# A change to a kernel

A Trainium2 kernel in raw Bass. Each change is traced through the code before it is run; then its result is given, and at the end why.

## The inputs

From the reference program:

~~~python
kernel_name = 'mk_macaron_d1_jaxref_r8_d86179'
_drawn_inputs = setup_inputs
def setup_inputs(seed: int=0):
    np.random.seed(seed)
    _w = jnp.asarray
    def _L0_attn_setup():
        import jax, jax.numpy as jnp
        import numpy as np
        import math
        D_MODEL, D_C, D_R, NH = (128, 128, 32, 16)
        HD = D_MODEL // NH
        B, T = (2, 256)
        def _rope_tables(T, d_R):
            inv_freq = 1.0 / 10000.0 ** (jnp.arange(0, d_R, 2, dtype=jnp.float32) / d_R)
            t = jnp.arange(T, dtype=jnp.float32)
            freqs = jnp.outer(t, inv_freq)
            return (jnp.cos(freqs), jnp.sin(freqs))
        def _rotary_apply(x, cos, sin):
            d = x.shape[-1]
            x1, x2 = (x[..., :d // 2], x[..., d // 2:])
            return jnp.concatenate([x1 * cos - x2 * sin, x2 * cos + x1 * sin], axis=-1)
        key = jax.random.key(seed)
        ks = jax.random.split(key, 8)
        s = lambda fan_in: 1.0 / math.sqrt(fan_in)
        return {'x': jax.random.normal(ks[0], (B, T, D_MODEL), jnp.float32), 'W_kv_down': jax.random.normal(ks[1], (D_MODEL, D_C), jnp.float32) * s(D_MODEL), 'W_k_up': jax.random.normal(ks[2], (D_C, D_MODEL), jnp.float32) * s(D_C), 'W_v_up': jax.random.normal(ks[3], (D_C, D_MODEL), jnp.float32) * s(D_C), 'W_q': jax.random.normal(ks[4], (D_MODEL, D_MODEL), jnp.float32) * s(D_MODEL), 'W_q_rope': jax.random.normal(ks[5], (D_MODEL, D_R), jnp.float32) * s(D_MODEL), 'W_k_rope': jax.random.normal(ks[6], (D_C, D_R), jnp.float32) * s(D_C), 'W_o': jax.random.normal(ks[7], (D_MODEL, D_MODEL), jnp.float32) * s(D_MODEL)}
    _L0_attn_in = _L0_attn_setup()
    def _L0_ffn_setup():
        import jax, jax.numpy as jnp
        import numpy as np
        TOP_K = 8
        NUM_EXPERTS = 32
        CAPACITY = 128
        key = jax.random.key(seed)
        k1, k2, k3, k4 = jax.random.split(key, 4)
        B, S, H, E, F = (2, 128, 128, NUM_EXPERTS, 96)
        return {'hidden_states': jax.random.normal(k1, (B, S, H), dtype=jnp.float32), 'gate_weight': jax.random.normal(k2, (E, H), dtype=jnp.float32) * 0.02, 'gate_up_proj': jax.random.normal(k3, (E, 2 * F, H), dtype=jnp.float32) * 0.02, 'down_proj': jax.random.normal(k4, (E, H, F), dtype=jnp.float32) * 0.02}
    _L0_ffn_in = _L0_ffn_setup()
    _d = {'L0_attn_x': _L0_attn_in['x'], 'L0_attn_W_kv_down': _L0_attn_in['W_kv_down'], 'L0_attn_W_k_up': _L0_attn_in['W_k_up'], 'L0_attn_W_v_up': _L0_attn_in['W_v_up'], 'L0_attn_W_q': _L0_attn_in['W_q'], 'L0_attn_W_q_rope': _L0_attn_in['W_q_rope'], 'L0_attn_W_k_rope': _L0_attn_in['W_k_rope'], 'L0_attn_W_o': _L0_attn_in['W_o'], 'L0_ffn_gate_weight': _L0_ffn_in['gate_weight'], 'L0_ffn_gate_up_proj': _L0_ffn_in['gate_up_proj'], 'L0_ffn_down_proj': _L0_ffn_in['down_proj']}
    _x0 = _d['L0_attn_x']
    _d['L0_attn_x'] = jax.random.normal(jax.random.fold_in(jax.random.key(seed), 1), (2, 1024, 128), dtype=_x0.dtype)
    del _x0
    return _d
def setup_inputs(seed=0):
    import zlib
    import numpy as np
    out = dict(_drawn_inputs(seed))
    spreads = {}
    factors = {'L0_ffn_gate_weight': 8.0, 'L0_ffn_gate_up_proj': 8.0, 'L0_ffn_down_proj': 8.0}
    for name, (base, spread) in spreads.items():
        noise = np.random.default_rng([zlib.crc32(name.encode()), seed]).standard_normal(out[name].shape)
        drawn = base * np.exp(spread * noise) if base else spread * noise
        out[name] = jnp.asarray(drawn.astype(out[name].dtype))
    for name, factor in factors.items():
        out[name] = (out[name] * factor).astype(out[name].dtype)
    return out
~~~

## The kernel

This version passes the check below. Parts that the changes do not touch are left out, as marked.

~~~python
from contextlib import ExitStack
import numpy as np
import concourse.bass as bass
from concourse import mybir
F32 = mybir.dt.float32
F32R = mybir.dt.float32r
BF16 = mybir.dt.bfloat16
ALU = mybir.AluOpType
ACT = mybir.ActivationFunctionType
AX = mybir.AxisListType
P = 128
B, T, D = 2, 1024, 128
N = B * T
NT = N // P
TB = T // P
NH, HD, DR = 16, 8, 32
E, F, TOPK, CAP = 32, 96, 8, 128
CE = 4
NCH = E // CE
BANK = 512
NPAIR = NH // 2
# ... lines 22 to 24 left out
VW = 32
SCALE = 1.0 / float(np.sqrt(HD + DR))
EPS = 1e-5
UNROUTED = 4096.0
MASKED = -1e30
LOWEST = -3e38
TAKEN = -1e38
NG = 4
TG = NT // NG
LEAST = CAP * E // TOPK // P + 1
NEAR = (LEAST + 1) * P
RING = 2
# ... lines 37 to 43 stand in the diff
NS = len(STEPS)
DIAG = [n for n, (j, i) in enumerate(STEPS) if i * P >= j * BANK]
UNITS = []
for jt in range(TB):
    for o in range(0, (jt + 1) * P, BANK):
        w = min(BANK, (jt + 1) * P - o)
        nq = BANK // w if BANK % w == 0 else 1
# ... lines 51 to 72 stand in the diff
ORDER = ((0, 1, 2, 3), YORDER, HORDER)
TORDER = ((0, 1, 2, 3), YORDER, HORDER, HORDER)
WBANK = (6, 7, 2, 3)
LBANK = ((2, 7), (6, 7))
PBANK = ((2, 3), (6, 5))
VALUES = [4 * NC + 2 + 4 * g for g in range(NG)]
NOPES = [(0, 0), (1, 0), (0, 2), (1, 2), (0, 1), (1, 1), (0, 3), (1, 3)]
ASM = [(side, c, h) for side in range(2) for h in range(2) for c in range(N // BANK)]
ASMBANK = ((2, 3, 4, 5), (0, 6, 7, 2), (3, 4, 5, 1), (0, 6, 7, 2))
NB = 6
BYDVE = [3] + [k for k in range(N // BANK, len(ASM)) if k % 4 >= 2]
def asm_outs(k):
    return k + 1 - sum(1 for v in BYDVE if v <= k), sum(1 for v in BYDVE if v <= k)
def build(nc, x_in, w_kv_down, w_k_up, w_v_up, w_q, w_q_rope, w_k_rope, w_o,
# ... lines 87 to 98 left out
    with ctx:
        guT_d = nc.dram_tensor("guT_d", [NCH, P, CE * 2 * F], F32).ap()
        dnT_d = nc.dram_tensor("dnT_d", [NCH, F, CE * D], F32).ap()
        kn_d = nc.dram_tensor("kn_d", [2, NH * HD, N], F32).ap()
        qn_d = nc.dram_tensor("qn_d", [2, NH * HD, N], F32).ap()
        x = sb("x", [P, NT, D])
        xn = sb("xn", [P, NT, D])
        xnT = sb("xnT", [D, N])
        sq = sb("sq", [P, 4, P])
        ident = sq[:, 0, :]
# ... lines 109 to 114 left out
        gate_n = sb("gate_n", [E, D])
        gateT = sb("gateT", [D, E])
# ... lines 117 to 124 left out
        wat = sb("wat", [P, 5, D])
# ... lines 126 to 131 left out
        unit = sb("unit", [P, 1])
# ... lines 133 to 170 left out
        place = [sb(f"place{q}", [P, NEAR], F32R, moe) for q in range(CE)]
# ... lines 172 to 176 left out
        Vst = [sb(f"Vst{p}", [P, NT, 2, VW], F32, att) for p in range(RING)]
        Kst = [[sb(f"Kst{p}{h}", [P, N], F32R, att) for h in range(2)] for p in range(RING)]
        Qst = [[sb(f"Qst{p}{h}", [P, N], F32R, att) for h in range(2)] for p in range(RING)]
        mxh = [sb(f"mxh{o}", [P, 4, TH], F32, att) for o in range(3)]
        mx = sb("mx", [P, 4, TH], F32, att)
        shf = [sb(f"shf{j}", [4 * TH, P], F32R, att) for j in range(HALFQ)]
# ... lines 183 to 197 left out
        probs = [sb(f"probs{p}", [P, 4, BANK], F32, att) for p in range(RING)]
        oS = [sb(f"oS{j}", [P, BANK], F32, att) for j in range(2)]
        att.close()
        attn = xn
        ps = ctx.enter_context(nc.psum_tensor("ps", [P, 8, BANK], F32))
# ... lines 203 to 212 left out
        turned, xnT_ready, logits_done = sem("turned"), sem("xnT_ready"), sem("logits_done")
# ... lines 214 to 230 left out
        nope_stored = [sem(f"nope_stored{u}") for u in range(2 * NC)]
        low_done, lowh_ready, lowl_ready, asm_done, asm_act, asm_dve = (
            sem(n) for n in ("low_done", "lowh_ready", "lowl_ready", "asm_done", "asm_act", "asm_dve"))
        rope_done, ra_ready, rb_ready, rsum_ready, hi_ready, lo_ready = (
            sem(n) for n in ("rope_done", "ra_ready", "rb_ready", "rsum_ready", "hi_ready", "lo_ready"))
        rope_copied, v_done, v_ready, vst_const, vst_ready = (
            sem(n) for n in ("rope_copied", "v_done", "v_ready", "vst_const", "vst_ready"))
        units_stacked, table_const, ones_in = sem("units_stacked"), sem("table_const"), sem("ones_in")
        stage_in = [[sem(f"stage_in{part}{p}") for p in range(RING)] for part in range(2)]
        shift_in = [[sem(f"shift_in{j}{p}") for p in range(RING)] for j in range(HALFQ)]
        mscores_done, mask_const, mx_ready, mx_joined, mx_turned, shf_ready = (
            sem(n) for n in ("mscores_done", "mask_const", "mx_ready", "mx_joined", "mx_turned", "shf_ready"))
        masked = sem("masked")
        scores_done, probs_ready, pv_done, oS_ready, o_turned, oden_ready, attn_ready, wo_done, out_s = (
            sem(n) for n in ("scores_done", "probs_ready", "pv_done", "oS_ready", "o_turned", "oden_ready", "attn_ready",
# ... lines 246 to 252 left out
        def _(e):
            for g in range(NG):
                b, r = g * TG // TB, g * TG % TB
# ... lines 256 to 270 left out
            for n, w in enumerate((w_kv_down, w_k_up, w_v_up, w_q, w_o)):
                e.dma_start(wat[:, n, :], w).then_inc(watt_in, 16)
            e.dma_start(wrope[:, 0, :], w_k_rope).then_inc(watt_in, 16)
            e.dma_start(wrope[:, 1, :], w_q_rope).then_inc(watt_in, 16)
            for c in range(NC):
# ... lines 276 to 281 left out
            for p in range(RING):
                for h in range(2):
                    e.dma_start(raw(Kst[p][h][ROWS:ROWS + 1, :]), onesf[:, :]).then_inc(ones_in, 16)
# ... lines 285 to 291 left out
            def stage_shift(pair, p, j):
                e.wait_ge(shf_ready, 2 * pair + j + 2)
                for h in range(2):
                    e.dma_start(raw(Qst[p][h][ROWS:ROWS + 1, j * B * BANK:(j + 1) * B * BANK]), raw(shf[j][h * B * TH:(h + 1) * B * TH, :])).then_inc(shift_in[j][p], 16)
            def stage_pair(pair, p, part):
                for h in range(2):
                    rows = bass.ds((pair * 2 + h) * HD, HD)
                    cols = slice(part * B * BANK, (part + 1) * B * BANK)
                    mid = ROPE3 + HD
                    e.dma_start(raw(Kst[p][h][mid:ROWS, cols]), kn_d[:, rows, cols]).then_inc(stage_in[part][p], 16)
                    e.dma_start(raw(Qst[p][h][ROPE3:mid + HD, cols]), qn_d[:, rows, cols]).then_inc(stage_in[part][p], 16)
                    e.dma_start(raw(Kst[p][h][ROPE3:mid, cols]), kn_d[0, rows, cols]).then_inc(stage_in[part][p], 16)
                    e.dma_start(raw(Qst[p][h][mid + HD:ROWS, cols]), qn_d[1, rows, cols]).then_inc(stage_in[part][p], 16)
            def pair_step(pair, p, half):
# ... lines 306 to 314 stand in the diff
                if part == 0:
                    stage_shift(0, 0, 0)
                for u in range(part * NC, (part + 1) * NC):
                    e.wait_ge(nope_stored[u], 32)
                stage_pair(1, 1, part)
            stage_shift(0, 0, 1)
            ring_loop(e, pair_step, 0, NPAIR - RING - 1)
            for j in range(HALFQ):
                stage_shift(NPAIR - 1, 1, j)
# ... lines 324 to 327 left out
            for i, g in enumerate(YORDER):
                b, r = g * TG // TB, g * TG % TB
# ... lines 330 to 333 left out
        def _(e):
# ... lines 335 to 340 left out
            e.sem_inc(mx_turned, 1)
            e.sem_inc(attn_ready, 2)
            e.sem_inc(shf_ready, 1)
            e.memset(unit[:, :], 1.0).then_inc(unit_set, 1)
# ... lines 345 to 350 left out
            for part in range(2):
                e.sem_inc(stage_in[part][0], 128)
# ... lines 353 to 369 left out
            half = DR // 2
            e.tensor_copy(wswap[:, :, 0:half], wrope[:, :, half:DR]).then_inc(rope_weights, 1)
            e.tensor_copy(wswap[:, :, half:DR], wrope[:, :, 0:half]).then_inc(rope_weights, 1)
            e.wait_ge(units_stacked, NC)
# ... lines 374 to 383 left out
            for p in range(RING):
                e.memset(Vst[p][:, :, :, HD:VW], 0.0).then_inc(vst_const, 1)
            e.wait_ge(vst_const, RING)
            for p in range(RING):
                e.memset(Vst[p][:, :, :, HD:HD + 1], 1.0).then_inc(vst_const, 1)
            def stage_values(pair, p):
                e.wait_ge(pv_done, NS * (pair + 1))
                e.tensor_copy(Vst[p][:, :, :, 0:HD], V[:, :, bass.ds(pair * 2, 2), :]).then_inc(vst_ready, 1)
            def causal(pair, p):
                for n in DIAG:
                    j, kt = STEPS[n]
                    lo = kt * P - j * BANK
                    for b in range(B):
# ... lines 397 to 403 stand in the diff
                    by_act, by_dve = asm_outs(k)
                    if k in BYDVE:
                        e.wait_ge(asm_dve, by_dve)
                    else:
                        e.wait_ge(asm_act, by_act)
                    st = (Qst, Kst)[side]
                    for to in range(2):
                        e.tensor_copy(st[1][to][0:ROPE3, piece(c)], st[0][0][0:ROPE3, piece(c)]).then_inc(rope_copied, 1)
            for u in range(2 * NC):
# ... lines 413 to 418 left out
            e.wait_ge(v_ready, NG)
            zero = e.to_reg(0.0)
            stage_values(0, 0)
            for pair in range(NPAIR):
                causal(pair, pair % RING)
            e.wait_ge(vst_ready, NPAIR)
            e.wait_ge(wo_done, 1)
            split(1)
        @blk.scalar
        def _(e):
# ... lines 429 to 432 left out
            e.sem_inc(xnT_ready, RING)
            e.wait_ge(unit_set, 1)
            def table_for(f):
                e.activation(spare[:, :], unit[:, :], f)
            table_for(ACT.Sqrt)
# ... lines 438 to 442 left out
            def turned_out(n, i):
                g = TORDER[n][i]
                e.wait_ge(turned, n * NG + i + 1)
                e.activation(xnT[:, g * BANK:(g + 1) * BANK], ps[:, turn_bank(n, i), :], ACT.Copy).then_inc(xnT_ready, 1)
# ... lines 447 to 453 left out
            def first_part(k, i):
# ... lines 455 to 457 left out
                e.activation(xp[:, t, 0, :], xn[:, t, :], ACT.Copy).then_inc(part0, 1)
            def copy_logits(k, i):
                g = ORDER[2 * k][i]
                e.wait_ge(logits_done, k * NG + i + 1)
                e.activation(flat(lg[:, g * TG:(g + 1) * TG, :]), ps[:, LBANK[k][i % RING], g * TG * E:(g + 1) * TG * E], ACT.Copy).then_inc(lg_copied, 1)
            def second_part(k, i):
# ... lines 464 to 466 left out
                e.activation(xp[:, t, 1, :], rem[i][:, :, :], ACT.Copy).then_inc(part1, 1)
            def exps(k):
                e.wait_ge(soft, 2 * (k + 1))
                e.activation(ze[:, :, :], ze[:, :, :], ACT.Exp).then_inc(exp_done, 1)
            def info_high(k):
                e.wait_ge(pr_ready, k + 1)
                e.activation(info[:, 2, :, :], pr[:, :, :], ACT.Copy).then_inc(info_step, 1)
            def info_mid(k):
                e.wait_ge(info_step, 3 * k + 2)
                e.activation(info[:, 3, :, :], wr[:, :, :], ACT.Copy).then_inc(info_step, 1)
            def experts(k):
                def gather_out(c, p):
                    e.wait_ge(gathered, k * NCH + c + 1)
                    e.wait_ge(gu_done, k * NCH + c + 1)
                    e.activation(flat(bufT[p][:, :, :]), ps[:, 0, :], ACT.Copy).then_inc(bufT_ready, 1)
# ... lines 482 to 506 left out
                step(0, 0, first=True)
                ring_loop(e, step, 1, NCH - 2)
                step(NCH - 1, 1, last=True)
                for i, j in enumerate(YORDER):
                    if j >= 1:
                        e.wait_ge(y_closed, k * (NC - 1) + i + 1)
                    else:
                        e.wait_ge(combined, ((k + 1) * NCH + RING) * CE)
                    e.activation(yT[:, j * BANK:(j + 1) * BANK], ps[:, 4 + j, :], ACT.Copy).then_inc(yT_ready, 1)
            def copy_weights(c):
                e.wait_ge(gu_turned, c + 1)
                e.activation(gus[c][:, :, :, :].rearrange("p (g e) s f -> p g (e s f)", g=2), ps[:, 4:6, 0:CE * F], ACT.Copy).then_inc(w_copied, 1)
                e.wait_ge(w_turned, c + 1)
                e.activation(flat(dns[c][:, :, :]), ps[0:F, 6, :], ACT.Copy).then_inc(w_copied, 1)
            root(0, 0)
            e.wait_ge(gate_turned, 1)
            e.activation(gateT[:, :], ps[:, 2, 0:E], ACT.Copy).then_inc(gate_copied, 1)
# ... lines 524 to 530 left out
            table_for(ACT.Exp)
# ... lines 532 to 548 left out
            experts(0)
            e.wait_ge(consts_in, 32)
            for c in range(NC):
                rows = slice(c * DR, (c + 1) * DR)
                e.activation(stacked[rows, :], sq[rows, 0, rows], ACT.Copy).then_inc(units_stacked, 1)
            for g in range(NG):
                root(1, g)
            e.wait_ge(w_stored, 32 * (NCH - RING))
            def compressed(i):
                c = YORDER[i]
# ... lines 559 to 564 stand in the diff
            def rope_high(side):
                e.wait_ge(rsum_ready, side + 1)
                e.activation(rh[side][:, :], ra[side][:, :], ACT.Copy).then_inc(hi_ready, 1)
            def assembled(k):
                side, c, h = ASM[k]
                e.wait_ge(asm_done, k + 1)
                e.activation((Qst, Kst)[side][0][h][0:ROWS, piece(c)], ps[0:ROWS, ASMBANK[k // NC][c], :], ACT.Copy).then_inc(asm_act, 1)
            def nope_whole(u):
                e.wait_ge(nope_done, u + 1)
                if u >= len(nw):
                    e.wait_ge(nl_ready, u - len(nw) + 1)
                e.activation(nw[u % len(nw)][:, :], ps[:, u % NC, :], ACT.Copy).then_inc(nw_ready, 1)
# ... lines 577 to 580 left out
            rope_high(1)
            for k in range(1, len(ASM)):
                if k not in BYDVE:
                    assembled(k)
            for u in range(2 * NC):
                nope_whole(u)
            for g in range(NG):
                e.wait_ge(v_done, g + 1)
                e.activation(V[:, TG * g:TG * (g + 1), :, :].rearrange("p a b c -> p (a b c)"), ps[:, g, :], ACT.Copy).then_inc(v_ready, 1)
# ... lines 590 to 596 stand in the diff
                for n, (j, kt) in enumerate(STEPS):
                    lo = max(0, kt * P - j * BANK)
                    for b in range(B):
                        e.wait_ge(scores_done, pair * 2 * NS + 2 * n + b + 1)
                        if b == 0:
                            e.wait_ge(pv_done, (pair + 2) * NS + n + 1 - RING)
                        e.activation(probs[n % RING][:, 2 * b:2 * b + 2, lo:BANK], ps[:, 2 * b:2 * b + 2, lo:BANK],
# ... lines 604 to 610 stand in the diff
            pair_step(NPAIR - 1, 1, 0)
            table_for(ACT.Sqrt)
            copy_values(NPAIR - 1, 1)
            root(2, 0)
            root(2, 1)
            turned_out(2, 2)
            turned_out(2, 3)
            first_part(1, 0)
            first_part(1, 1)
# ... lines 620 to 624 left out
            table_for(ACT.Exp)
# ... lines 626 to 639 left out
        def _(e):
# ... lines 641 to 645 left out
            def add(n, i):
                if n == 1:
                    e.wait_ge(wo_done, i + 1)
                    g, bank = HORDER[i], WBANK[i]
                else:
                    e.wait_ge(y_turned, (n // 2) * NG + i + 1)
                    g, bank = YORDER[i], i % RING
                e.tensor_tensor(x[:, group(g), :], x[:, group(g), :], ps[:, bank, :].rearrange("p (t d) -> p t d", d=D), ALU.add).then_inc(added, 1)
# ... lines 654 to 668 left out
            def norm(m, i):
# ... lines 670 to 675 left out
                for t in tiles(g):
                    e.tensor_scalar(xn[:, t, :], x[:, t, :], mv[:, t, 0:1], rstd[:, t:t + 1],
                                    ALU.subtract, ALU.mult).then_inc(xn_ready, 1)
# ... lines 679 to 692 left out
            def choice(k, i):
# ... lines 694 to 696 left out
                e.tensor_scalar(rep[:, g, :], rep[:, g, :], TAKEN, UNROUTED, ALU.is_ge, ALU.mult).then_inc(unrouted, 1)
            def pos_of(k, first, last):
                return ps[:, PBANK[k][first > 0], first * TG * E:last * TG * E].rearrange("p (t e) -> p t e", e=E)
            def masked_positions(k, first, last):
                e.wait_ge(unrouted, k * NG + (1 if last == 1 else NG))
                e.wait_ge(pos_done, 2 * k + 1 + (first > 0))
                t = slice(first * TG, last * TG)
                e.tensor_tensor(posm[:, t, :], pos_of(k, first, last), rep[:, t, :], ALU.add).then_inc(posm_ready, 1)
# ... lines 705 to 717 left out
            def weights(k):
# ... lines 719 to 723 left out
                e.scalar_tensor_tensor(out=pr[:, :, :], in0=ze[:, :, 0:E], scalar=0.25, in1=wide_of(rden[:, :]), op0=ALU.mult, op1=ALU.mult).then_inc(pr_ready, 1)
# ... lines 725 to 757 left out
            def half_early():
                for i in range(RING):
                    e.wait_ge(turned, 2 * NG + i + 1)
                    e.tensor_copy(xnT[:, HORDER[i] * BANK:(HORDER[i] + 1) * BANK], ps[:, turn_bank(2, i), :]).then_inc(xnT_ready, 1)
                for i in range(RING):
                    add(1, i)
                for i in range(RING):
                    stat(2, i)
                for i in range(RING):
                    moment(2, i)
                    variance(2, i)
                normalise(NPAIR - 1, 1)
                norm(2, 0)
# ... lines 771 to 807 left out
            def experts(k):
                e.wait_ge(nact_ready, k + 1)
                n = e.value_load(nact[0:1, 0:1], min_val=LEAST, max_val=NT)
                def slots(c, p):
# ... lines 812 to 816 left out
                    e.scalar_tensor_tensor(out=tok[p][:, :], in0=idx[:, :, 1], scalar=float(P), in1=idx[:, :, 0],
                                           op0=ALU.mult, op1=ALU.add).then_inc(slot_step, 1)
# ... lines 819 to 827 left out
                def place_near(c, p):
                    u = k * NCH + c
                    for q in range(CE):
                        e.wait_ge(combined, (u + 1) * CE + q + 1)
                        e.tensor_scalar(place[q][:, :], iota_s[:, 0:NEAR], tok[p][:, q:q + 1], None, ALU.is_equal).then_inc(placed, 1)
                def step(c, p):
# ... lines 834 to 839 left out
                    e.scalar_tensor_tensor(out=flat(ga[:, :, :]), in0=flat(th[:, :, :]), scalar=1.0, in1=ps[0:F, 1, :],
                                           op0=ALU.add, op1=ALU.mult).then_inc(silu_step, 1)
                    e.wait_ge(silu_step, 2 * u + 2)
                    e.tensor_tensor(flat(hT[:, :, :]), flat(ga[:, :, :]), ps[0:F, 2, :], ALU.mult).then_inc(silu_step, 1)
# ... lines 844 to 909 left out
            def rotate(side):
                e.wait_ge(rope_done, side + 1)
                e.tensor_tensor(ra[side][:, :], ps[:, 4 + 2 * side, :], cs[:, 0, :], ALU.mult).then_inc(ra_ready, 1)
                if side:
                    e.wait_ge(rsum_ready, side)
                e.tensor_tensor(rb[:, :], ps[:, 5 + 2 * side, :], cs[:, 1, :], ALU.mult).then_inc(rb_ready, 1)
# ... lines 916 to 924 left out
            e.wait_ge(w_stored, 32 * (NCH - RING))
            e.wait_ge(cs_in, 16 * 2 * NC)
            rotate(0)
            low_rest(0)
            rope_low(0)
            rotate(1)
            low_rest(1)
            rope_low(1)
            for k in BYDVE:
# ... lines 934 to 945 stand in the diff
                        if pair * NU + m >= RING:
                            e.wait_ge(mx_ready, pair * NU + m + 1)
                        e.tensor_tensor_reduce(summed[m % RING][:, 0:w], s, maskf[:, BANK - w:BANK], 1.0, LOWEST,
                                               ALU.add, ALU.max, to).then_inc(mx_ready, 1)
                    else:
                        e.tensor_reduce(to, s.rearrange("p (q k) -> p q k", k=w), AX.X, ALU.max).then_inc(mx_ready, 1)
            def shift(pair, j):
# ... lines 953 to 966 stand in the diff
                for b in range(B):
                    dst = attn[:, b * TB + 4 * j:b * TB + 4 * j + 4, pair * 2 * HD:(pair + 1) * 2 * HD].rearrange("p t (h c) -> p t h c", h=2)
                    ins = e.tensor_tensor(dst, o[:, :, 2 * b:2 * b + 2, 0:HD],
# ... lines 970 to 993 stand in the diff
            experts(1)
            for g in range(NG):
                add(2, g)
        @blk.tensor
        def _(e):
            e.sem_inc(gu_done, RING)
            e.sem_inc(eo_done, RING)
            e.sem_inc(combined, 2 * CE)
            e.sem_inc(mx_ready, RING)
            e.sem_inc(probs_ready, RING)
            e.sem_inc(pv_done, 2 * NS)
            e.sem_inc(oS_ready, 2)
            e.sem_inc(o_turned, 2)
            def idle_work(bank, times):
                for _ in range(times):
                    e.matmul(ps[:, bank, :], zerosb[:, 0:P], zerosb[:, :], start=True, stop=True, skip_group_check=True)
            def turn(n, i, src, idle=0):
                g = TORDER[n][i]
                e.wait_ge(xnT_ready, n * NG + i + 1)
# ... lines 1013 to 1015 left out
                for q in range(TG):
                    ins = e.transpose(ps[:, turn_bank(n, i), q * P:(q + 1) * P], src[:, g * TG + q, :], ident)
# ... lines 1018 to 1025 left out
            def logits(k, i, idle=1):
# ... lines 1027 to 1030 left out
                e.wait_ge(xnT_ready, 3 * k * NG + i + 1 + RING)
                for t in range(g * TG, (g + 1) * TG):
                    ins = e.matmul(ps[:, LBANK[k][i % RING], t * E:(t + 1) * E], xnT[:, t * P:(t + 1) * P], gateT[:, :], start=True, stop=True)
                ins.then_inc(logits_done, 1)
            def turn_weights(c, idle=1):
# ... lines 1036 to 1038 left out
                for q in range(2 * CE):
                    ins = e.transpose(ps[:, 4 + q // CE, (q % CE) * F:(q % CE + 1) * F], wgn[c % WRING][:, q, :], ident[0:F, 0:F])
                ins.then_inc(gu_turned, 1)
                e.wait_ge(w_copied, 2 * c + 2)
                for q in range(CE):
                    ins = e.transpose(ps[0:F, 6, q * D:(q + 1) * D], wdn[c % WRING][:, q, :], ident)
# ... lines 1045 to 1066 left out
            def experts(k):
# ... lines 1068 to 1108 left out
                def turn_sums(i):
                    e.wait_ge(yT_ready, k * NC + i + 1)
# ... lines 1111 to 1205 left out
            e.transpose(ps[:, 2, 0:E], gate_n[:, :], ident[0:E, 0:E]).then_inc(gate_turned, 1)
# ... lines 1207 to 1229 left out
            def compress(i):
                c = YORDER[i]
                e.wait_ge(xnT_ready, NG + i + 1 + RING)
                if i >= RING:
                    e.wait_ge(ckvT_ready, i - 1)
                e.matmul(ps[:, 2 + i % RING, :], wat[:, 0, :], xnT[:, c * BANK:(c + 1) * BANK], start=True, stop=True).then_inc(ckv_done, 1)
# ... lines 1236 to 1249 left out
            def assemble(r):
# ... lines 1251 to 1255 left out
                elif r == 1:
                    e.wait_ge(rsum_ready, 2)
                    e.wait_ge(asm_act, 1)
                elif r == 2:
# ... lines 1260 to 1262 left out
                if r >= 2:
                    by_act, by_dve = asm_outs((r - 1) * NC - 1)
                    e.wait_ge(asm_act, by_act)
                    e.wait_ge(asm_dve, by_dve)
                for table, src, rows in ((choose[:, side, 0, h, :], lh, ROWS), (choose[:, side, 1, h, :], ll, ROWS),
                                         (spread[:, side, 0, :], rh, ROPE3), (spread[:, side, 1, :], rl, ROPE3)):
                    for c in range(NC):
# ... lines 1270 to 1274 left out
            def nope(u):
                side, c = NOPES[u]
                src, w = ((xnT, 3), (ckvT, 1))[side]
                if u >= NC:
                    e.wait_ge(nw_ready, u - NC + 1)
                e.matmul(ps[:, u % NC, :], wat[:, w, :], src[:, c * BANK:(c + 1) * BANK], start=True, stop=True, skip_group_check=True).then_inc(nope_done, 1)
            def values(g):
                e.wait_ge(nw_ready, NC + g + 1)
                for q in range(TG):
                    t = TG * g + q
                    ins = e.matmul(ps[:, g, q * P:(q + 1) * P], ckvT[:, t * P:(t + 1) * P], wat[:, 2, :], start=True, stop=True)
                ins.then_inc(v_done, 1)
            def beside(m):
                if m % 2 == 0 and m // 2 < 2 * NC:
                    nope(m // 2)
                if m in VALUES:
                    values(VALUES.index(m))
            e.wait_ge(xnT_ready, 2 * NG + RING)
            e.wait_ge(ckvT_ready, NC)
            rope(0)
            low(0)
            low(1)
            rope(1)
            for r in range(len(ASM) // NC):
# ... lines 1299 to 1324 stand in the diff
                                 maskQw[:, 2 * P - w:2 * P].unsqueeze(1).broadcast_to([P, nq, w]), start=True, stop=False, skip_group_check=True)
                    for i in range(nq):
                        h, b = (q0 + i) // B, (q0 + i) % B
                        ins = e.matmul(ps[:, bank, i * w:(i + 1) * w], Qst[p][h][0:ROWS, column(b, jt * P):column(b, jt * P) + P],
# ... lines 1329 to 1360 stand in the diff
                    e.wait_ge(probs_ready, pair * 2 * NS + 2 * n + b + 1)
                    for h in range(2):
                        ins = e.matmul(ps[:, 2 * b + h, lo:BANK], Kst[p][h][0:ROWS + 1, column(b, kt * P):column(b, kt * P) + P],
                                       Qst[p][h][0:ROWS + 1, column(b, j * BANK) + lo:column(b, j * BANK) + BANK],
                                       start=True, stop=True, skip_group_check=True)
# ... lines 1366 to 1377 stand in the diff
                    e.wait_ge(probs_ready, pair * 2 * NS + 2 * n + 2 + RING)
# ... lines 1379 to 1411 stand in the diff
                            turn(2, i, attn)
                    if last and n == NS - 2:
# ... lines 1414 to 1423 stand in the diff
            e.wait_ge(attn_ready, 2 * NPAIR + 2)
            for i in range(RING, NG):
                turn(2, i, attn)
            for i in range(RING, NG):
                project_out(i)
            turn(3, 0, xn, 2)
            turn(3, 1, xn, 2)
            logits(1, 0, 1)
            logits(1, 1, 1)
# ... lines 1433 to 1449 left out
    before = (a[:, None] < a[None, :]).astype(np.float32)
# ... lines 1451 to 1462 left out
def kernel(**inputs):
# ... lines 1464 to 1471 left out
    args.append(nc.dram_tensor("out_0", (B, T, D), F32, kind="ExternalOutput").ap())
# ... lines 1473 to 1475 left out
~~~

## The check

Each version is built for the chip and then run in the instruction-level simulator with its race detector on. The run must end, and the outputs must be finite and agree with the reference within bounds. A version can fail by a data race, a semaphore race, a deadlock, NaN or inf, wrong values, a read of memory that it has not written, or a refusal by the build. The simulator fills memory that was never written with NaN and refuses most reads of bytes that still belong to an earlier tile.

## Change 1, to the kernel above

~~~diff
--- before.py
+++ after.py
@@ -37,7 +37,7 @@
 WRING = 4
 STILL = LEAST - 2
 HALFQ = T // BANK
-STEPS = [(0, 0), (0, 1), (1, 0), (0, 2), (1, 1), (0, 3), (1, 2), (1, 3), (1, 7), (1, 6), (1, 5), (1, 4)]
+STEPS = [(0, 0), (0, 1), (0, 2), (0, 3), (1, 0), (1, 1), (1, 2), (1, 3), (1, 7), (1, 6), (1, 5), (1, 4)]
 EARLY = max(n for n, (j, i) in enumerate(STEPS) if j == 0 or i < BANK // P)
 OPENS = [min(n for n, (jj, _) in enumerate(STEPS) if jj == j) for j in range(T // BANK)]
 CLOSES = [max(n for n, (jj, _) in enumerate(STEPS) if jj == j) for j in range(T // BANK)]
@@ -51,22 +51,31 @@
         UNITS += [(jt, o, w, q, nq) for q in range(0, 4, nq)]
 EARLYU = sum(1 for u in UNITS if u[0] < BANK // P)
 NU = len(UNITS)
-TURNED = EARLYU + 1
 def column(b, t):
     return (t // BANK * B + b) * BANK + t % BANK
 def turn_bank(n, i):
     return WBANK[i] if n == 2 and i < RING else i % RING
 def piece(c):
     return slice(column(c // HALFQ, c % HALFQ * BANK), column(c // HALFQ, c % HALFQ * BANK) + BANK)
-def place_of(m):
-    return m if m < TURNED else m + 1
-def unit_at(s):
-    return s if s < TURNED else s - 1
-SHARE = [4, 3, 4, 3, 4, 3, 4, 4, 3, 3, 3, 0]
-LASTU = max(n for n in range(NS) if SHARE[n])
+SHARE = [4, 3, 2, 2, 4, 4, 4, 4, 2, 2, 3, 4]
+AHEAD = SHARE[NS - 1]
 LATE = OPENS[1]
 TH = BANK // P
-BEFORE = [sum(SHARE[:n]) for n in range(NS + 1)]
+BEFORE = [AHEAD + sum(SHARE[:n]) for n in range(NS + 1)]
+LATETURN, OLDOUT, EARLYTURN, NEWOUT = 0, 1, 3, CLOSES[0] + 2
+MBANKS = 3
+def quarter(n, k):
+    return BEFORE[n] + SHARE[n] * k // 4
+TURNPLACES = [quarter(n, 2) for n in (LATETURN, OLDOUT, EARLYTURN, NEWOUT)]
+ROUND = NU + len(TURNPLACES)
+def unit_place(m):
+    return m + sum(1 for v in TURNPLACES if v <= m)
+def turn_place(i):
+    return TURNPLACES[i] + i
+def ring_bank(place):
+    return 7 - place % MBANKS
+def out_bank(pair, j):
+    return ring_bank(turn_place((3, 1)[j])) if pair + 1 + j < NPAIR else 5
 NC = N // BANK
 YORDER = (2, 3, 1, 0)
 HORDER = (0, 2, 1, 3)
@@ -306,9 +315,9 @@
                 stage_shift(pair + 1, 1 - p, 0)
                 e.wait_ge(scores_done, pair * 2 * NS + 2 * EARLY + 2)
                 stage_pair(pair + RING, p, 0)
-                stage_shift(pair + 1, 1 - p, 1)
                 e.wait_ge(scores_done, (pair + 1) * 2 * NS)
                 stage_pair(pair + RING, p, 1)
+                stage_shift(pair + 1, 1 - p, 1)
             for part in range(2):
                 for u in range(part * NC, (part + 1) * NC):
                     store_nope(u)
@@ -397,7 +406,7 @@
                         e.wait_ge(probs_ready, pair * 2 * NS + 2 * n + b + 1 + RING)
                         block = probs[n % RING][:, 2 * b:2 * b + 2, lo:lo + P]
                         e.affine_select(block, block, [[0, 2], [1, P]], ALU.is_ge, zero, base=0, channel_multiplier=-1).then_inc(masked, 1)
-                    if n == DIAG[2] and pair + 1 < NPAIR:
+                    if n == DIAG[3] and pair + 1 < NPAIR:
                         stage_values(pair + 1, 1 - p)
             for k, (side, c, h) in enumerate(ASM):
                 if h == 0:
@@ -559,6 +568,7 @@
                 e.wait_ge(ckv_done, i + 1)
                 e.activation(ckvT[:, c * BANK:(c + 1) * BANK], ps[:, 2 + i % RING, :], ACT.Copy).then_inc(ckvT_ready, 1)
             transposed(1, after=compressed)
+            table_for(ACT.Exp)
             def low_high(side):
                 e.wait_ge(low_done, side + 1)
                 e.activation(lh[side][:, :], ps[:, side, :], ACT.Copy).then_inc(lowh_ready, 1)
@@ -590,7 +600,7 @@
             def copy_values(pair, j):
                 e.wait_ge(pv_done, (pair + 2) * NS + CLOSES[j] + 1)
                 e.wait_ge(o_turned, pair * 2 + j + 1)
-                e.activation(oS[j][:, :], ps[:, 4 + j, :], ACT.Copy).then_inc(oS_ready, 1)
+                e.activation(oS[j][:, :], ps[:, 4, :], ACT.Copy).then_inc(oS_ready, 1)
             def pair_step(pair, p, half, first=False):
                 if first:
                     e.wait_ge(nl_ready, 2 * NC)
@@ -604,7 +614,7 @@
                                      ACT.Exp, scale=SCALE).then_inc(probs_ready, 1)
                     if n == 0 and not first:
                         copy_values(pair - 1, 1)
-                    if n == CLOSES[0] + 2:
+                    if n == CLOSES[0] + 1:
                         copy_values(pair, 0)
             pair_step(0, 0, 0, first=True)
             ring_loop(e, pair_step, 1, NPAIR - 2)
@@ -934,12 +944,10 @@
                 side, c, h = ASM[k]
                 e.wait_ge(asm_done, k + 1)
                 e.tensor_copy((Qst, Kst)[side][0][h][0:ROWS, piece(c)], ps[0:ROWS, ASMBANK[k // NC][c], :]).then_inc(asm_dve, 1)
-            def maxima(pair, first, last, banks=RING):
+            def maxima(pair, first, last):
                 for m in range(first, last):
-                    if m == TURNED:
-                        shift(pair, 0)
                     jt, o, w, q, nq = UNITS[m]
-                    s = ps[:, 7 - place_of(m) % banks, 0:nq * w]
+                    s = ps[:, ring_bank(unit_place(m)), 0:nq * w]
                     to = mxh[0 if jt < TH else 1 + o // BANK][:, q:q + nq, jt % TH]
                     e.wait_ge(mscores_done, pair * NU + m + 1)
                     if nq == 1 and o + w == (jt + 1) * P:
@@ -953,14 +961,14 @@
                 if pair >= 1:
                     e.wait_ge(shift_in[j][(pair - 1) % RING], 32 * ((pair - 1) // RING + 1))
                 e.wait_ge(mx_turned, 2 * pair + j + 2)
-                e.tensor_scalar(shf[j][:, :], ps[0:4 * TH, 7 - j, 0:P], -1.0, None, ALU.mult).then_inc(shf_ready, 1)
+                e.tensor_scalar(shf[j][:, :], ps[0:4 * TH, ring_bank(turn_place((2, 0)[j])), 0:P], -1.0, None, ALU.mult).then_inc(shf_ready, 1)
             def join(pair):
                 e.wait_ge(mx_ready, (pair + 1) * NU + RING)
                 e.tensor_tensor(mx[:, :, :], mxh[1][:, :, :], mxh[2][:, :, :], ALU.max).then_inc(mx_joined, 1)
             def normalise(pair, j):
                 u = pair * 2 + j
                 e.wait_ge(o_turned, u + 3)
-                o = ps[:, 4 + j, :].rearrange("p (t s c) -> p t s c", t=4, s=4)
+                o = ps[:, out_bank(pair, j), :].rearrange("p (t s c) -> p t s c", t=4, s=4)
                 e.wait_ge(attn_ready, u + 2)
                 e.reciprocal(ord_[:, :, :], o[:, :, :, HD]).then_inc(oden_ready, 1)
                 e.wait_ge(oden_ready, u + 1)
@@ -970,24 +978,32 @@
                                           ord_[:, :, 2 * b:2 * b + 2].unsqueeze(3).broadcast_to([P, 4, 2, HD]), ALU.mult)
                 ins.then_inc(attn_ready, 1)
             def attend(pair, first=False, last=False):
-                if not last:
-                    maxima(pair + 1, 0, BEFORE[1])
+                late, old, early, new = TURNPLACES
+                if last:
+                    shift(pair, 1)
+                    normalise(pair - 1, 1)
+                    normalise(pair, 0)
+                    half_early()
+                    return
+                maxima(pair + 1, AHEAD, late)
+                shift(pair, 1)
+                maxima(pair + 1, late, old)
                 if not first:
                     normalise(pair - 1, 1)
-                if last:
-                    normalise(pair, 0)
-                    half_early()
-                else:
-                    turned_at = BEFORE[CLOSES[0] + 3]
-                    maxima(pair + 1, BEFORE[1], turned_at)
-                    normalise(pair, 0)
-                    maxima(pair + 1, turned_at, NU)
-                    join(pair + 1)
-                    shift(pair + 1, 1)
+                maxima(pair + 1, old, early)
+                shift(pair + 1, 0)
+                maxima(pair + 1, early, new)
+                normalise(pair, 0)
+                maxima(pair + 1, new, NU)
+                join(pair + 1)
+                if pair + 2 < NPAIR:
+                    maxima(pair + 2, 0, AHEAD)
             e.wait_ge(mask_const, 2)
-            maxima(0, 0, NU, banks=4)
+            maxima(0, 0, TURNPLACES[2])
+            shift(0, 0)
+            maxima(0, TURNPLACES[2], NU)
             join(0)
-            shift(0, 1)
+            maxima(1, 0, AHEAD)
             for pair in range(NPAIR):
                 attend(pair, first=pair == 0, last=pair == NPAIR - 1)
             route(1)
@@ -1299,26 +1315,38 @@
                 if r == 1:
                     idle_work(0, 5)
                 assemble(r)
-            def maxima(pair, p, half, first, last, banks=RING):
+            def bank_free(pair, place):
+                if place < 0:
+                    pair, place = pair - 1, place + ROUND
+                turns = [turn_place(i) for i in range(len(TURNPLACES))]
+                if pair < 0:
+                    by_act, by_dve = asm_outs(len(ASM) - 1)
+                    e.wait_ge(asm_act, by_act)
+                    e.wait_ge(asm_dve, by_dve)
+                elif place == turns[0] and pair >= 1:
+                    e.wait_ge(shf_ready, 2 * pair + 1)
+                elif place == turns[1] and pair >= 2:
+                    e.wait_ge(attn_ready, 2 * pair)
+                elif place == turns[2]:
+                    e.wait_ge(shf_ready, 2 * pair + 2)
+                elif place == turns[3] and pair >= 1:
+                    e.wait_ge(attn_ready, 2 * pair + 1)
+                elif place in turns:
+                    bank_free(pair, place - MBANKS)
+                else:
+                    e.wait_ge(mx_ready, pair * NU + place - sum(1 for v in turns if v < place) + 1 + RING)
+            def maxima(pair, first, last, with_values=False):
+                p, half = pair % RING, pair // RING
                 for m in range(first, last):
-                    if m == TURNED:
-                        turn_maxima(pair, 0)
                     jt, o, w, q0, nq = UNITS[m]
-                    if m == EARLYU and banks == RING:
+                    if m == 0 and pair == 1:
+                        e.wait_ge(rope_copied, 4 * NC)
+                    if m == 0:
+                        e.wait_ge(stage_in[0][p], 128 * (half + 1))
+                    elif m == EARLYU:
                         e.wait_ge(stage_in[1][p], 128 * (half + 1))
-                    elif m == 0 and banks != RING:
-                        by_act, by_dve = asm_outs(len(ASM) - 1)
-                        e.wait_ge(asm_act, by_act)
-                        e.wait_ge(asm_dve, by_dve)
-                    bank = 7 - place_of(m) % banks
-                    held = place_of(m) - banks
-                    if held == TURNED:
-                        e.wait_ge(shf_ready, 2 * pair + 2)
-                    elif held >= 0:
-                        e.wait_ge(mx_ready, pair * NU + unit_at(held) + 1 + RING)
-                    elif banks == RING:
-                        e.wait_ge(mx_ready, pair * NU + RING)
-                        e.wait_ge(shf_ready, 2 * pair + 1)
+                    bank = ring_bank(unit_place(m))
+                    bank_free(pair, unit_place(m) - MBANKS)
                     covered = nq > 1
                     if covered:
                         e.matmul(ps[:, bank, :].rearrange("p (q k) -> p q k", k=w), identb[:, :],
@@ -1329,32 +1357,20 @@
                                        Kst[p][h][0:ROWS, column(b, o):column(b, o) + w], start=not covered,
                                        stop=True, skip_group_check=True)
                     ins.then_inc(mscores_done, 1)
-                    if banks != RING:
+                    if with_values:
                         beside(m)
             def turn_maxima(pair, j):
+                place = turn_place((2, 0)[j])
                 if j == 0:
                     e.wait_ge(mx_ready, pair * NU + EARLYU + RING)
+                    bank_free(pair, place - MBANKS)
                 else:
                     e.wait_ge(mx_joined, pair + 1)
-                e.transpose(ps[0:4 * TH, 7 - j, 0:P], (mxh[0], mx)[j][:, :, :].rearrange("p q t -> p (q t)"), ident).then_inc(mx_turned, 1)
-            maxima(0, 0, 0, 0, NU, banks=4)
-            turn_maxima(0, 1)
-            e.wait_ge(vst_const, 2 * RING)
-            e.wait_ge(v_ready, NG)
-            e.wait_ge(ones_in, 16 * 2 * RING)
-            def turn_out(pair, j):
-                u = pair * 2 + j
-                e.wait_ge(oS_ready, u + 1 + 2)
-                for q in range(4):
-                    ins = e.transpose(ps[:, 4 + j, q * P:(q + 1) * P], oS[j][:, q * P:(q + 1) * P], ident)
-                ins.then_inc(o_turned, 1)
-            def project_out(i):
-                g = HORDER[i]
-                e.wait_ge(xnT_ready, 2 * NG + i + 1 + RING)
-                for t in range(g * TG, (g + 1) * TG):
-                    ins = e.matmul(ps[:, WBANK[i], (t - g * TG) * D:(t - g * TG + 1) * D], xnT[:, t * P:(t + 1) * P], wat[:, 4, :], start=True, stop=True)
-                ins.then_inc(wo_done, 1)
-            def scores(pair, p, n, unit=None):
+                    if pair + 1 < NPAIR:
+                        bank_free(pair + 1, place - MBANKS)
+                e.transpose(ps[0:4 * TH, ring_bank(place), 0:P], (mxh[0], mx)[j][:, :, :].rearrange("p q t -> p (q t)"), ident).then_inc(mx_turned, 1)
+            def scores(pair, n, unit=None):
+                p = pair % RING
                 j, kt = STEPS[n]
                 lo = max(0, kt * P - j * BANK)
                 for b in range(B):
@@ -1366,12 +1382,43 @@
                         if h == 1:
                             ins.then_inc(scores_done, 1)
                     if unit:
-                        unit(n - 1, b, 4)
-            def pair_step(pair, p, half, first=False, last=False):
+                        unit(n - 1, b)
+            maxima(0, 0, TURNPLACES[2], with_values=True)
+            turn_maxima(0, 0)
+            maxima(0, TURNPLACES[2], NU - 4, with_values=True)
+            e.wait_ge(v_ready, NG)
+            e.wait_ge(ones_in, 16 * 2 * RING)
+            e.wait_ge(shift_in[0][0], 32)
+            scores(0, 0)
+            maxima(0, NU - 4, NU)
+            maxima(1, 0, AHEAD)
+            e.wait_ge(vst_const, 2 * RING)
+            def turn_out(pair, j):
+                u = pair * 2 + j
+                e.wait_ge(oS_ready, u + 1 + 2)
+                if pair + 1 + j < NPAIR:
+                    bank_free(pair + 1 + j, turn_place((3, 1)[j]) - MBANKS)
+                else:
+                    e.wait_ge(shf_ready, 2 * NPAIR + 1)
+                    e.wait_ge(attn_ready, u + 2)
+                for q in range(4):
+                    ins = e.transpose(ps[:, out_bank(pair, j), q * P:(q + 1) * P], oS[j][:, q * P:(q + 1) * P], ident)
+                ins.then_inc(o_turned, 1)
+            def project_out(i):
+                g = HORDER[i]
+                e.wait_ge(xnT_ready, 2 * NG + i + 1 + RING)
+                for t in range(g * TG, (g + 1) * TG):
+                    ins = e.matmul(ps[:, WBANK[i], (t - g * TG) * D:(t - g * TG + 1) * D], xnT[:, t * P:(t + 1) * P], wat[:, 4, :], start=True, stop=True)
+                ins.then_inc(wo_done, 1)
+            def pair_step(pair, first=False, last=False):
+                p, half = pair % RING, pair // RING
                 e.wait_ge(vst_ready, pair + 1)
-                def unit(n, k, of):
+                def unit(n, k):
+                    a, b = quarter(n, k), quarter(n, k + 1)
                     if not last:
-                        maxima(pair + 1, 1 - p, half + p, BEFORE[n] + SHARE[n] * k // of, BEFORE[n] + SHARE[n] * (k + 1) // of)
+                        maxima(pair + 1, a, min(b, NU))
+                    if pair + 2 < NPAIR and b > NU:
+                        maxima(pair + 2, max(a, NU) - NU, b - NU)
                 def weighted(n):
                     j, kt = STEPS[n]
                     lo = max(0, kt * P - j * BANK)
@@ -1379,33 +1426,23 @@
                     if n in DIAG:
                         e.wait_ge(masked, pair * B * len(DIAG) + B * (DIAG.index(n) + 1))
                     if n == OPENS[j]:
-                        e.wait_ge(attn_ready, pair * 2 + j + 1)
+                        e.wait_ge(oS_ready, pair * 2 + j + 2)
                     for q in range(4):
                         b, h = q // 2, q % 2
-                        ins = e.matmul(ps[VW * q:VW * (q + 1), 4 + j, lo:BANK], Vst[p][:, b * TB + kt, h, :], probs[n % RING][:, q, lo:BANK],
+                        ins = e.matmul(ps[VW * q:VW * (q + 1), 4, lo:BANK], Vst[p][:, b * TB + kt, h, :], probs[n % RING][:, q, lo:BANK],
                                        start=(n == OPENS[j]), stop=(n == CLOSES[j]), skip_group_check=True)
                         if q == 3:
                             ins.then_inc(pv_done, 1)
-                    unit(n, 2, 4)
-                    unit(n, 3, 4)
                 for n in range(NS):
-                    if n == 1 and not first:
-                        turn_out(pair - 1, 1)
-                    if n == 0 and not last:
-                        if first:
-                            e.wait_ge(rope_copied, 4 * NC)
-                        e.wait_ge(stage_in[0][1 - p], 128 * (half + p + 1))
                     if n + 1 == LATE:
                         e.wait_ge(shift_in[1][p], 32 * (half + 1))
-                    if n == CLOSES[0] + 3:
-                        turn_out(pair, 0)
                     if n + 1 < NS:
-                        scores(pair, p, n + 1, unit)
+                        scores(pair, n + 1, unit)
                     elif not last:
                         e.wait_ge(shift_in[0][1 - p], 32 * (half + p + 1))
-                        scores(pair + 1, 1 - p, 0)
-                    if n == LASTU + 1 and not last:
-                        turn_maxima(pair + 1, 1)
+                        scores(pair + 1, 0)
+                        unit(n, 0)
+                        unit(n, 1)
                     if last and n == NS - 3:
                         e.wait_ge(attn_ready, 2 * NPAIR + 1)
                         for i in range(RING):
@@ -1414,10 +1451,18 @@
                         for i in range(RING):
                             project_out(i)
                     weighted(n)
-            e.wait_ge(shift_in[0][0], 32)
-            scores(0, 0, 0)
+                    if n == LATETURN:
+                        turn_maxima(pair, 1)
+                    if n == OLDOUT and not first:
+                        turn_out(pair - 1, 1)
+                    if n == EARLYTURN and not last:
+                        turn_maxima(pair + 1, 0)
+                    if n == NEWOUT:
+                        turn_out(pair, 0)
+                    unit(n, 2)
+                    unit(n, 3)
             for pair in range(NPAIR):
-                pair_step(pair, pair % RING, pair // RING, first=pair == 0, last=pair == NPAIR - 1)
+                pair_step(pair, first=pair == 0, last=pair == NPAIR - 1)
             idle_work(0, 6)
             turn_out(NPAIR - 1, 1)
             idle_work(1, 2)
~~~

### Trace

1. The hunks in diff order.
 - `STEPS`: all four j=0 steps now come first.
 - Constants: `SHARE`, `AHEAD`, `TURNPLACES`, and a three-bank ring (5, 6, 7) from `ring_bank`.
 - DMA queue: `stage_shift(pair + 1, 1 - p, 1)` moves after `stage_pair(..., 1)`.
 - gpsimd: values are staged at `DIAG[3]`.
 - Scalar: an extra `table_for(ACT.Exp)`; `copy_values` reads bank 4 only, and for j=0 runs at `CLOSES[0] + 1`.
 - Vector: `maxima`, `shift` and `normalise` take ring banks; `attend` is reordered.
 - Tensor: `bank_free` is new; `maxima`, `turn_maxima`, `turn_out`, `unit`, `weighted` and `pair_step` change, and `scores(0, 0)` moves before the last units of pair 0.

2. Numbers.
 - `UNITS` per jt 0..7 is 1, 2, 4, 4, 5, 6, 8, 8, so EARLYU=11 and NU=38. `SHARE` sums to 38 and AHEAD=4.
 - `BEFORE` = 4, 8, 11, 13, 15, 19, 23, 27, 31, 33, 35, 38, 42.
 - CLOSES=[3, 11], OPENS=[0, 4], EARLY=7, NEWOUT=5.
 - `TURNPLACES` = [6, 9, 14, 21]; turn places are 6, 10, 16, 24 (banks 7, 6, 6, 7).
 - ROUND=42 is a multiple of 3, so the ring continues across rounds.

3. Does each unit get issued exactly once, in the order Vector consumes it? Step pair issues units of pair+1 from 4 up; at n=11 `quarter` runs 38..42, so `maxima(pair + 2, 0..4)` follows. The prologue issues all of pair 0 and four of pair 1. Vector's `attend` goes 4–6, shift, 6–9, normalise old, 9–14, shift early, 14–21, normalise new, 21–38, join, next 0–4. Each Tensor turn comes after `weighted(n)`, with units up to `quarter(n, 2)` issued: 6, 9, 14, 21. The two orders match, so neither engine waits for work the other holds behind it. For pair 6, `pair + 2 < NPAIR` is false on both sides.

4. Does `bank_free` name the right release counts?
 - Unit places: place 21 is m=18, count pair*38+18+1+2, with the two initial increments of `mx_ready` included.
 - Place 6 of round r holds `shift(r-1, 1)`: `shf_ready` is 1+2(r-1)+2 = 2r+1, as waited.
 - Place 16 holds `shift(r, 0)`: 2r+2, as waited.
 - Place 10 holds `normalise(r-2, 1)`: `attn_ready` is 2+2(r-2)+2 = 2r, as waited.
 - Place 24 holds `normalise(r-1, 0)`: 2r+1, as waited.
 - Empty places (6, 10, 24 in round 0; 10 in round 1) recurse to place−3, which is a unit.
 - Places 0–2 of round 0 reach pair −1 and wait for `asm_act` and `asm_dve`, replacing the removed assembly wait and also covering the reads of Qst[0] and Kst[0].
 Every ring write is therefore behind the last read of its bank.

5. The tail has no round 8. `turn_out(6, 1)`, `turn_out(7, 0)` and `turn_out(7, 1)` all use bank 5. They wait `shf_ready` 17, meaning shift(7, 1) after the join of all units, and `attn_ready` 15, 16, 17. Those are the finishes of normalise(6, 0), (6, 1), (7, 0). `turn_maxima(7, 1)` writes bank 7 after `mx_joined` 8. The transposes at n=9 use banks 6 and 7 after `attn_ready` 17. No bank there overlaps a live reader.

6. One PV accumulator, bank 4, now serves both halves. Can j=1 start over j=0? `weighted(4)` waits `oS_ready` pair*2+3; with two initial increments that includes `copy_values(pair, 0)`. Scalar reaches that copy after the exponentials of n=4, whose scores Tensor issued at n=3; it needs PVs 0–3 and `o_turned` from the previous pair. At n=0 the wait 2*pair+2 covers `copy_values(pair-1, 1)`, which follows the first exponential of this pair, issued at the previous n=11. No cycle appears, and `start` comes on full-width steps (0,0) and (1,0). Each q writes its own 32-partition quadrant; the Trainium skill's PSUM page says the start flag clears bits per bank and written quadrant, so the four groups do not erase one another.

7. Is the oS buffer reused early? `copy_values` waits `o_turned` pair*2+j+1, with two initial counts: turn_out(pair−1, j) has finished. For j=1 that is OLDOUT at n=1 of step pair, well before the copy in step pair+1.

8. Late shift path. Tensor does `turn_maxima(pair, 1)` after `weighted(0)`, Vector shifts, and the queue stages before the wait `shift_in[1][p]` at n=3. The queue's end of step pair−1 only waits `scores_done` for pair−1, then runs `stage_pair(pair+1, ..., 1)` and that shift. For pair 0, `stage_shift(0, 0, 1)` follows the preamble stores. `turn_maxima(0, 0)` comes after 14 units and nopes 0–6; nope(6) waits `nw_ready` 3, whose stores precede `stage_shift(0, 0, 0)` on the queue. The left-out `nl_ready` lines are not seen, but the new point adds only nope(6) to the former dependence.

9. Staging reuse. `stage_pair(pair+2, p, 0)` waits through n=7; steps 8–11 use j=1 and kt≥4, so Qst and Kst part 1 only. All maxima of that pair were issued a step earlier on Tensor. Unit 0 waits `stage_in[0]` 128*(half+1), unit 11 waits `stage_in[1]`; pair 0 needs 128, which the gpsimd increment supplies, and pair 2's DMAs come after Tensor has passed that wait. `rope_copied` 16 is waited at pair 1, unit 0.

10. Could mxh or mx be overwritten? The ahead units write mxh[0] only after shift(pair+1, 0) saw `mx_turned`; mxh[1] and mxh[2] are written after the join on the same strictly FIFO Vector queue, with `mx_turned` (behind `mx_joined`) waited before any late unit. The next join comes after shift(pair, 1), so mx is safe. shf[j] waits for the previous pair's DMA through `shift_in`.

11. Early `scores(0, 0)` writes banks 0–3: `v_ready` 4 shows the values were copied out, since beside ends at m=30, under 34. `ones_in` and `shift_in[0][0]` cover row ROWS. `vst_const` is waited before the first `weighted`. Only a PSUM write moved before Scalar's `nl_ready` wait.

12. gpsimd: DIAG is 0–3, 8–11. `stage_values(pair+1)` at n=3 waits `pv_done` NS*(pair+2), reached when pair−1 is finished, and Vst[1-p] is then free. The `masked` counts follow the DIAG index on both sides. The extra table load writes only `spare`, on Scalar, from `unit`, already behind `unit_set`.

13. The riskiest new access is the shared bank 4 at n=4; `e.wait_ge(oS_ready, pair * 2 + j + 2)` closes it. Ring reuse is closed by exact counts, and the tail by the explicit bank-5 waits. No failure was found; the residual risk lies in left-out lines around the prologue. The forecast is a pass.

Verdict before the run: it passes the check (chance of passing: 86 in 100).

### Result

The version passed the check. It also gave the right result on a Trainium2 chip.

## Why change 1 passed

A near version deadlocked:

~~~text
DeadlockException: Deadlock detected!
simulate(): machine quiescent with 28 timeline(s) still parked — deadlock:
  core 0 I-1439: parked on SemWait { wait: SyncWait { sync_type: semaphore, id: 231, ant_name: Some("scores_done"), wait_mode: sem_ge_imm, wait_value: Some(173), wait_reg: None }, receive_overhead_ns: 4 }
  core 0 I-348: parked on SemWait { wait: SyncWait { sync_type: semaphore, id: 229, ant_name: Some("shf_ready"), wait_mode: sem_ge_imm, wait_value: Some(17), wait_reg: None }, receive_overhead_ns: 0 }
[cut]
~~~

From that version to this one:

~~~diff
--- before.py
+++ after.py
@@ -1367,5 +1367,6 @@
                 else:
                     e.wait_ge(mx_joined, pair + 1)
-                    bank_free(pair + 1, place - MBANKS)
+                    if pair + 1 < NPAIR:
+                        bank_free(pair + 1, place - MBANKS)
                 e.transpose(ps[0:4 * TH, ring_bank(place), 0:P], (mxh[0], mx)[j][:, :, :].rearrange("p q t -> p (q t)"), ident).then_inc(mx_turned, 1)
             def scores(pair, n, unit=None):
~~~

The easiest place to break was the last late-maxima turn. In `turn_maxima(7, 1)`, `place` is 6 and `place - MBANKS` is 3. The call `bank_free(pair + 1, place - MBANKS)` would then ask for round 8. Place 3 is a unit place, so that call ends in a wait for `mx_ready` 8*38 + 3 + 1 + 2 = 310. The semaphore stops at 8*38 + 2 = 306, because only eight pairs of 38 units exist. `if pair + 1 < NPAIR:` skips the call.

The near version lacks exactly that guard, and its message fits. `shf_ready` 17 is 1 + 16 shifts, so the missing one is the last, shift(7, 1), which needs that transpose. `scores_done` 173 is 7*24 + 5, the first batch of step n=2 of pair 7. Tensor would issue it only after the turn at `LATETURN`. The printed message does not name the Tensor wait itself, so that link is likely.

Bank 7 needs no further wait there. `e.wait_ge(mx_joined, pair + 1)` asks for 8, and `join(7)` follows `mx_ready` 306, so every unit has been read. The deciding rule comes from the code: a wait must not exceed the increments that the program issues.

The trace in hindsight. The forecast was right. Step 5 came nearest: it says the tail has no round 8 and that `turn_maxima(7, 1)` waits for `mx_joined` 8. It never names the guard, nor the count of 310 against 306 that the guard avoids, so the sharpest deadlock risk was closed only implicitly. Step 4's release counts recount correctly: 2r+1, 2r+2, 2r and 2r+1, and pair*38 + 21 for place 21. Step 13 ranked the shared bank 4 as riskiest; its wait does hold. Step 8 rested partly on the left-out `nl_ready` lines, and the result settles that doubt for this program's order, on the simulator and in the chip run.

To carry over. When a ring's release wait is computed for the next round, evaluate it for the last round as well, and compare the wait value with the total number of increments the program issues.
